# A change to a kernel

A Trainium2 kernel in Tile for eight cores. Each change is traced through the code before it is run; then its result is given, and at the end why.

## The inputs

From the reference program:

~~~python
kernel_name = 'mk_adj_resnorm_d4_adj_r2_6e0825'
~~~

The reference program's inputs, by name, type and shape, before any split over the cores:

~~~text
x: bfloat16 [8, 1024, 64]
adj: bfloat16 [1024, 1024]
L0_gnn_H: bfloat16 [1024, 64]
L0_gnn_W: bfloat16 [64, 64]
L0_gnn_W_ind: bfloat16 [64, 64]
L0_gnn_a_node: bfloat16 [64]
L0_gnn_a_gn: bfloat16 [64]
L0_gnn_a_ge: bfloat16 [64]
L0_gnn_fcW: bfloat16 [64, 128]
L0_gnn_fcb: bfloat16 [128]
L0_gnn_av: bfloat16 [128]
L1_gnn_Wh: bfloat16 [8, 64, 128]
L1_gnn_bh: bfloat16 [8, 128]
L1_gnn_W_out: bfloat16 [1024, 64]
L1_gnn_b_out: bfloat16 [64]
L2_gnn_intervention_value: bfloat16 [1, 64]
L2_gnn_W1: bfloat16 [64, 128]
L2_gnn_b1: bfloat16 [64]
L2_gnn_W2: bfloat16 [64, 64]
L2_gnn_b2: bfloat16 [64]
L3_gnn_W: bfloat16 [64, 64]
L3_gnn_a: bfloat16 [128]
~~~

## The kernel

This version passes the check below. Parts that the changes do not touch are left out, as marked.

~~~python
import numpy as np
import ml_dtypes
import concourse.bass as bass
import concourse.tile as tile
from concourse import mybir
F32 = mybir.dt.float32
BF = mybir.dt.bfloat16
ACT = mybir.ActivationFunctionType
ALU = mybir.AluOpType
AX = mybir.AxisListType
_N_CORES = 8
_GROUPS = [list(range(8))]
_SLOTS = 12
_NEG = -1.0e30
def input_shard_spec():
    return {"x": (("core_a", "core_b", "hbm"), None, None)}
def _windows():
    w = (1.0 + np.arange(1024)) ** -0.5
    w = w / w.mean()
    p = np.clip(0.00390625 * w[:, None] * w[None, :], 0.0, 1.0)
    np.fill_diagonal(p, 1.0)
    pg = np.stack([1.0 - np.prod(1.0 - p[g * 64:(g + 1) * 64], axis=0) for g in range(16)])
# ... lines 23 to 37 left out
_NB, _NBG, _LO, _WID, _TOP, _OFF, _SLT = _windows()
_WMAX = max(max(w) for w in _WID[:4])
_OKN = 651
_ALL = 127.5
def _constants():
    idx = np.arange(128)
    tri = np.tile(np.triu(np.ones((64, 64), np.float32)), (2, 1))
# ... lines 45 to 49 left out
    iota = np.tile(np.arange(256, dtype=np.float32), (128, 1))
    half = (idx[:, None] // 64 == np.arange(2)[None]).astype(np.float32)
    e63 = (idx[:, None] % 64 == 63).astype(np.float32)
# ... lines 53 to 59 left out
    return np.ascontiguousarray(np.concatenate(cols, 1)), offs
def kernel(tc, ins, outs):
    _emit(tc, ins, outs, None)
def _emit(tc, ins, outs, dbg):
    nc = tc.nc
    V, S, G, T = nc.vector, nc.scalar, nc.gpsimd, nc.tensor
    def mm(out, lhsT, rhs, start=True, stop=True):
        return T.matmul(out, lhsT, rhs, start=start, stop=stop, skip_group_check=True)
    from contextlib import ExitStack
    with ExitStack() as ctx:
        cp = ctx.enter_context(tc.sbuf_pool(name="consts", bufs=1))
        wp = ctx.enter_context(tc.sbuf_pool(name="work", bufs=1))
        rp = ctx.enter_context(tc.sbuf_pool(name="rot", bufs=2))
        pp = ctx.enter_context(tc.psum_pool(name="psum", bufs=1))
        def pa(name):
            return pp.tile([128, 1024], F32, name=name, tag="A", bufs=2)
        def pb(shape, name, dt=F32):
            return pp.tile(shape, dt, name=name, tag="B", bufs=3)
        def pc_(shape, name, dt=F32):
            return pp.tile(shape, dt, name=name, tag="C", bufs=1)
        home = {}
        def sb(shape, name, dt=BF, tag=None, pool=wp):
            tag = tag or name
            return home.setdefault(tag, pool).tile(shape, dt, name=name, tag=tag)
        def cb(shape, name, dt=BF, tag=None):
            return sb(shape, name, dt, tag, cp)
# ... lines 86 to 88 left out
        cst = cb([128, cnp.shape[1]], "cst")
        def cc(k, p0=0, p1=128):
            a, b = coff[k]
            return cst[p0:p1, a:b]
        def load(shape, name, src, eng=None, dt=BF):
            t_ = cb(shape, name, dt)
            (eng or nc.sync).dma_start(out=t_[:], in_=src)
            return t_
        col = lambda k: ins[k][:].rearrange("(p o) -> p o", o=1)
        row = lambda k: ins[k][:].rearrange("(o f) -> o f", o=1).to_broadcast([128, 64])
        eye = cb([128, 128], "eye")
        eye_d = nc.inline_tensor(np.eye(128).astype(ml_dtypes.bfloat16), name="keye")
        nc.sync.dma_start(out=eye[:], in_=eye_d[:, :])
        I128 = eye[:]
# ... lines 103 to 122 left out
        lod = nc.inline_tensor(np.tile(np.concatenate([np.array(_LO, np.float32).T.reshape(-1),
# ... lines 124 to 128 left out
        Wo = load([128, 8, 64], "Wo", ins["L1_gnn_W_out"][:, :].rearrange("(h d) f -> d h f", d=128))
        nc.gpsimd.dma_start(out=fcW[64:128, :], in_=ins["L0_gnn_fcW"][:, :])
        adjT = cb([128, 8, 1024], "adjT")
        for mt in range(8):
            nc.sync.dma_start_transpose(out=adjT[:, mt, :], in_=ins["adj"][:, mt * 128:(mt + 1) * 128])
        bo = load([128, 64], "bo", row("L1_gnn_b_out"), nc.gpsimd)
# ... lines 135 to 149 left out
        def okay(src, op, val, eng=None):
            sh = list(src.shape)
            n = int(np.prod(sh[1:]))
            o = okt[0:sh[0], okn[0]:okn[0] + n]
            if len(sh) == 3:
                o = o.rearrange("p (a b) -> p a b", a=sh[1])
            elif len(sh) == 4:
                o = o.rearrange("p (a b c) -> p a b c", a=sh[1], b=sh[2])
            (eng or G).tensor_scalar(o, src, val, None, op)
            okn[0] += n
# ... lines 160 to 167 left out
        def layernorm(pre, outs_, parts=2):
            n = 8 // parts
            for i in range(parts):
                c = slice(i * n, i * n + n)
                st = rp.tile([128, n, 6], F32, name="ln_st", tag="ln_st")
                ag = rp.tile([128, n, 2], F32, name="ln_ag", tag="ln_ag")
                for t in range(n):
                    V.bn_stats(st[:, t, :], pre[:, i * n + t, :])
                for t in range(n):
                    V.bn_aggr(ag[:, t, :], st[:, t, :])
                lnv = rp.tile([128, n], F32, name="ln_ln", tag="ln_ln")
                S.activation(lnv[:], ag[:, :, 1], ACT.Ln, bias=eps[:])
                rstd = rp.tile([128, n], F32, name="ln_rstd", tag="ln_rstd")
                S.activation(rstd[:], lnv[:], ACT.Exp, scale=-0.5)
                cent = rp.tile([128, n, 64], F32, name="ln_cent", tag="ln_cent")
                V.tensor_tensor(cent[:], pre[:, c, :], ag[:, :, 0:1].to_broadcast([128, n, 64]), ALU.subtract)
                for eng, o in outs_:
                    eng.tensor_tensor(o[:, c, :], cent[:], rstd[:, :, None].to_broadcast([128, n, 64]), ALU.mult)
        ps = pb([64, 1024], "ps_xT", BF)
# ... lines 187 to 193 left out
        ps = pb([128, 512], "ps_mT", BF)
# ... lines 195 to 198 left out
        ps = pb([64, 64], "ps_wt", BF)
        T.transpose(ps[:], Wx[:, 0:64], I64)
        WT = cb([64, 64], "WT")
        V.tensor_copy(WT[:], ps[:])
        ps = pb([64, 2], "ps_wa")
# ... lines 204 to 214 left out
        for mt in range(8):
            mm(prk_[:, mt, :], cc("triu"), mem[:, mt, :], start=mt == 0, stop=False)
        for mt in range(7):
# ... lines 218 to 223 left out
        iotaW = cb([128, _WMAX, 16], "iotaW")
        G.tensor_copy(iotaW[:], cc("iota")[:, 1:_WMAX + 1][:, :, None].to_broadcast([128, _WMAX, 16]))
        N_ = cb([128, _SLT], "Nmask")
        L_ = cb([128, _SLT], "Lsel")
        negc = cb([128, 1], "negc", F32)
        V.memset(negc[:], _NEG)
        G.memset(N_[:], _NEG)
        G.memset(L_[:], 0.0)
        iota1 = cc("iota")
        Sel = [None] * 8
        def selectors(t):
            W = max(_WID[t])
            if t < 4:
                sel = cb([128, W, 16], f"sel{t}")
                for w0, w1 in ((0, W // 2), (W // 2, W)):
                    V.tensor_tensor(sel[:, w0:w1, :], iotaW[:, w0:w1, :],
                                    kl[:, t:t + 1, :, :].rearrange("p o m g -> p o (m g)").to_broadcast([128, w1 - w0, 16]),
                                    ALU.is_equal)
                Sel[t] = [[sel[:, 0:_WID[t][mt], 2 * mt + hf] for hf in range(2)] for mt in range(8)]
                return
            sel = cb([128, sum(_WID[t]), 2], f"sel{t}")
            sl = []
            o = 0
            for mt in range(8):
                W = _WID[t][mt]
                for hf in range(2):
                    G.tensor_scalar(sel[:, o:o + W, hf], iota1[:, 1:W + 1], key[:, mt, 2 * t + hf:2 * t + hf + 1],
                                    None, ALU.is_equal)
                sl.append([sel[:, o:o + W, hf] for hf in range(2)])
                o += W
            Sel[t] = sl
        for t in (0, 1, 4, 5, 6, 7):
            selectors(t)
        bg.__exit__(None, None, None)
        ph = pa("ps_h")
# ... lines 259 to 281 left out
        for hf in range(2):
# ... lines 283 to 299 left out
        ps = pb([64, 128], "ps_heT", BF)
# ... lines 301 to 356 left out
        ps = pb([128, 512], "ps_oe", BF)
# ... lines 358 to 366 left out
        ps = pc_([128, 8, 64], "ps_whT", BF)
# ... lines 368 to 376 left out
        Wb = sb([128, 8, 2, 64], "Wb", BF, "G2")
        V.tensor_copy(Wb[:], W0[:])
        V.tensor_copy(Wb[:, :, :, 63], psb[:, :, None].to_broadcast([128, 8, 2]))
        ps = pc_([128, 8, 64], "ps_A")
# ... lines 381 to 384 left out
        Wp2 = cb([128, 8, 128], "Wp2")
        ps = pc_([128, 8, 128], "ps_wp", BF)
        for h in range(8):
            T.transpose(ps[:, h, :], Wb[:, h, :, :].rearrange("p a f -> p (a f)"), I128)
        S.activation(Wp2[:], ps[:], ACT.Copy)
        ps = pc_([128, 8, 64], "ps_B2")
        for h in range(8):
            mm(ps[:, h, :], Wb[:, h, :, :].rearrange("p a f -> p (a f)"), Wo[:, h, :])
        B2 = cb([128, 8, 65], "B2")
        S.activation(B2[:, :, 0:64], ps[:], ACT.Copy, scale=0.01)
        V.tensor_copy(B2[:, :, 64], cc("e63").to_broadcast([128, 8]))
        def gather(out, t, lhs, bk):
            started = set()
            for mt in range(8):
                W = _WID[t][mt]
                for hf in range(2):
                    lo = _LO[2 * t + hf][mt]
                    x0, x1_ = max(lo, bk * 512), min(lo + W, bk * 512 + 512)
                    if x0 < x1_:
                        mm(out[hf * 64:hf * 64 + 64, x0 - bk * 512:x1_ - bk * 512], lhs(mt, hf),
                           Sel[t][mt][hf][:, x0 - lo:x1_ - lo], start=hf not in started, stop=False)
                        started.add(hf)
        def tops(t):
            a, b = _TOP[2 * t], _TOP[2 * t + 1]
            return [(slice(0, 128), a)] if a == b else [(slice(0, 64), a), (slice(64, 128), b)]
        def neg(t):
            for bk in range((_NB[t] + 3) // 4):
                pn = pc_([128, 512], "ps_N")
                gather(pn, t, lambda mt, hf: adjT[:, mt, t * 128 + hf * 64:t * 128 + hf * 64 + 64], bk)
                for r, n in tops(t):
                    n = min(n - bk * 512, 512)
                    if n > 0:
                        o = _OFF[t] + bk * 512
                        S.activation(N_[r, o:o + n], pn[r, 0:n], ACT.Identity, scale=-_NEG, bias=negc[r, :])
# ... lines 419 to 426 left out
        for hf in range(2):
# ... lines 428 to 445 left out
        U = cb([128, 8, 65, 4], "U")
# ... lines 447 to 449 left out
        for t2 in range(4):
# ... lines 451 to 461 left out
            DA = rp.tile([128, 2, 2, 64, 4], BF, name="DA", tag="P", bufs=3)
            S.activation(DA[:].rearrange("p a b f k -> p (a b) k f"), pDv.rearrange("p a b k f -> p (a b) k f"), ACT.Copy)
            z = rp.tile([128, 2, 64, 4], BF, name="z", tag="z")
            V.tensor_tensor(z[:], DA[:, :, 0], beta[:, tq, None, :].to_broadcast([128, 2, 64, 4]), ALU.mult)
            V.tensor_tensor(z[:], z[:], DA[:, :, 1], ALU.add)
            E = rp.tile([128, 2, 64, 4], BF, name="E", tag="E")
# ... lines 468 to 476 left out
        for hf in range(2):
# ... lines 478 to 543 left out
        ps = pb([128, 8, 64], "ps_xaX", BF)
        for t in range(8):
            for hf in range(2):
                r = slice(hf * 64, hf * 64 + 64)
                xx_gate = T.transpose(ps[r, t, :], xa[r, t, :], eye[r, hf * 64:hf * 64 + 64])
        xaX = cb([128, 8, 64], "xaX")
        V.tensor_copy(xaX[:], ps[:])
        Q = cb([128, 8, 8, 64], "Q")
        def query(th, hh):
            pq = pa("ps_q")
            pqv = pq[:].rearrange("p (a t j) -> p a t j", a=4, t=4)
            for h in range(4):
                for hf in range(2):
                    r = slice(hf * 64, hf * 64 + 64)
                    mm(pqv[r, h], A2[r, 4 * hh + h, :], xaX[r, th * 4:th * 4 + 4, :], start=h % 2 == 0, stop=False)
            prod = rp.tile([128, 4, 4, 64], BF, name="prod", tag="P", bufs=3)
            V.tensor_tensor(prod[:], pqv, xaX[:, None, th * 4:th * 4 + 4, :].to_broadcast([128, 4, 4, 64]), ALU.mult)
            return th, hh, pq, prod
        def query2(th, hh, pq, prod):
            for a in range(2):
                mm(pq[:, a * 512:a * 512 + 512], cc("cneg"), prod[:, 2 * a:2 * a + 2].rearrange("p h t j -> p (h t j)"), start=False)
            S.activation(Q[:, th * 4:th * 4 + 4, 4 * hh:4 * hh + 4, :].rearrange("p t h j -> p h t j"),
                         pq[:].rearrange("p (a t j) -> p a t j", a=4, t=4), ACT.Copy)
        Vs = cb([128, _SLT // 128, 2, 64], "Vs")
        def keys(t):
            for bk in range((_NB[t] + 3) // 4):
                px = pc_([128, 512], "ps_x")
                gather(px, t, lambda mt, hf: xa[:, mt, :], bk)
                for r, n in tops(t):
                    n = min(n - bk * 512, 512)
                    if n > 0:
                        V.tensor_copy(L_[r, _OFF[t] + bk * 512:_OFF[t] + bk * 512 + n], px[r, 0:n])
            pv = pc_([128, _NB[t] * 128], "ps_V", BF)
            for b in range(_NB[t]):
                T.transpose(pv[:, b * 128:(b + 1) * 128], L_[:, _OFF[t] + b * 128:_OFF[t] + (b + 1) * 128], I128)
            V.tensor_copy(Vs[:, _OFF[t] // 128:_OFF[t] // 128 + _NB[t], :, :].rearrange("p b a f -> p (b a f)"), pv[:])
# ... lines 580 to 583 left out
        Uall = cb([128, 8, 8, 64], "Uall")
        rhA = cb([128, 8, 2, 4], "rhA", F32)
        c2A = cb([128, 8], "c2A", F32)
        units = []
        for t in range(8):
            nb = [_NBG[2 * t], _NBG[2 * t + 1]]
            lst = [(hf, b) for b in range(max(nb)) for hf in range(2) if b < nb[hf]]
            tiles = [lst[i:i + 2] for i in range(0, len(lst), 2)]
            for i, u in enumerate(tiles):
                units.append((t, u, i == len(tiles) - 1))
        pU = {}
        def scores(t, u):
            pS = pa("ps_S")
            for i, (hf, b) in enumerate(u):
                r = slice(hf * 64, hf * 64 + 64)
                q = slice(_OFF[t] + b * 128, _OFF[t] + (b + 1) * 128)
                mm(pS[:, i * 512:(i + 1) * 512], L_[r, q], Q[r, t, :, :].rearrange("p h j -> p (h j)"), stop=False)
            for i, (hf, b) in enumerate(u):
                r = slice(hf * 64, hf * 64 + 64)
                q = slice(_OFF[t] + b * 128, _OFF[t] + (b + 1) * 128)
                e = hf * 64
                mm(pS[:, i * 512:(i + 1) * 512].rearrange("p (h j) -> p h j", h=8), N_[r, q],
                   eye[r, e:e + 64][:, None, :].to_broadcast([64, 8, 64]), start=False)
            P = rp.tile([128, 1024], BF, name="P", tag="P", bufs=3)
            n = len(u) * 512
            S.activation(P[:, 0:n], pS[:, 0:n], ACT.Exp)
            return P
        def values(t, u, last, P):
            if t not in pU:
                pU[t] = pb([128, 512], "ps_U")
            for i, (hf, b) in enumerate(u):
                mm(pU[t][hf * 64:hf * 64 + 64, :], Vs[:, _OFF[t] // 128 + b, hf, :], P[:, i * 512:(i + 1) * 512],
                   start=b == 0, stop=b == _NBG[2 * t + hf] - 1)
            if last:
                V.tensor_copy(Uall[:, t, :, :].rearrange("p h j -> p (h j)"), pU.pop(t)[:])
        def hidden(t):
            pz = [pb([128, 8, 64], "ps_z") for _ in range(2)]
            for h in range(8):
                for hf in range(2):
                    r = slice(hf * 64, hf * 64 + 64)
                    mm(pz[hf][:, h, :], Wp2[r, h, :], Uall[r, t, h, :])
            R = rp.tile([128, 8, 2, 64], BF, name="R", tag="R", bufs=2)
            S.activation(R[:, :, 0, :], pz[0][:], ACT.Relu, scale=0.99)
            V.tensor_scalar(R[:, :, 1, :], pz[1][:], 0.0, 0.99, ALU.max, ALU.mult)
            pys = [pb([128, 4, 65], "ps_yh") for _ in range(2)]
            for h in range(8):
                for hf in range(2):
                    r = slice(hf * 64, hf * 64 + 64)
                    mm(pys[h // 4][r, h % 4, :], Uall[r, t, h, :], B2[r, h, :], start=h % 4 == 0, stop=False)
            for h in range(8):
                mm(pys[h // 4][:, h % 4, 0:64], R[:, h, :, :].rearrange("p a j -> p (a j)"), Wo[:, h, :], start=False)
            rh = rhA[:, t]
            yr = rp.tile([128, 2, 4, 64], BF, name="yr", tag="z")
            for a in range(2):
                V.reciprocal(rh[:, a], pys[a][:, :, 64])
                V.tensor_tensor(yr[:, a], pys[a][:, :, 0:64], rh[:, a, :, None].to_broadcast([128, 4, 64]), ALU.mult)
            ph_ = pb([128, 64], "ps_hacc")
            for h in range(8):
                mm(ph_[:], I128, yr[:, h // 4, h % 4, :], start=h == 0, stop=h == 7)
            V.tensor_copy(hb[:, t, :], ph_[:])
            V.tensor_tensor(V2[:, t, 0:64], ph_[:], bo[:], ALU.add)
        hb = cb([128, 8, 64], "hb", BF, "keyP")
        V2 = cb([128, 8, 65], "V2", BF, "hN")
        HK = cb([66, 1024], "HK", BF, "OHn")
        HQ = cb([66, 1024], "HQ", BF, "OHp")
        G.memset(V2[:, :, 64:65], 1.0)
        G.memset(HK[64:66, :], 1.0)
        def out_prologue(hf):
# ... lines 652 to 657 left out
            hx = rp.tile([128, 4, 66], BF, name="hx", tag="E")
# ... lines 659 to 666 left out
        def out_scores(nh, m2):
            pS = pa("ps_S2")
            cols = slice(nh * 512, nh * 512 + 512)
            for i in range(2):
                mt = 2 * m2 + i
                mm(pS[:, i * 512:i * 512 + 512], HK[:, mt * 128:(mt + 1) * 128], HQ[:, cols], stop=False)
                mm(pS[:, i * 512:i * 512 + 512], I128, negT[:, mt, cols], start=False)
            P = rp.tile([128, 2, 512], BF, name="P", tag="P", bufs=3)
            S.activation(P[:].rearrange("p a b -> p (a b)"), pS[:], ACT.Exp)
            return nh, m2, P
        pO = {}
        def out_values(nh, m2, P):
            if nh not in pO:
                pO[nh] = pb([128, 4, 65], "ps_O")
            for i in range(2):
                mt = 2 * m2 + i
                for t in range(4):
                    mm(pO[nh][:, t, :], P[:, i, t * 128:(t + 1) * 128], V2[:, mt, :],
                       start=m2 == 0 and i == 0 and t == 0, stop=mt == 7)
# ... lines 686 to 688 left out
        def out_finish(a):
            c = slice(a * 4, a * 4 + 4)
            V.reciprocal(ro[:, c], pO[a][:, :, 64])
            V.tensor_tensor(oo[:, c, :], pO[a][:, :, 0:64], ro[:, c, None].to_broadcast([128, 4, 64]), ALU.mult)
            V.scalar_tensor_tensor(oo[:, c, :], oo[:, c, :], 0.01, oo[:, c, :], ALU.mult, ALU.max)
            V.tensor_tensor(pre1[:, c, :], oo[:, c, :], x1[:, c, :], ALU.add)
        negT = adjN
# ... lines 696 to 700 left out
        for i, (t, u, last) in enumerate(units):
            P = scores(t, u)
# ... lines 703 to 789 left out
        V.tensor_copy(xb2[:, :, 1, :], xb2[:, :, 0, :])
        if dbg is not None and "x2" in dbg:
            nc.sync.dma_start(out=dbg["x2"][:, :].rearrange("(t p) f -> p t f", p=128), in_=x2[:])
        x2c_i = [None]
        def layer2(x2, xb2):
            ps = pb([128, 1024], "ps_x2T", BF)
            for t in range(8):
                T.transpose(ps[:, t * 128:(t + 1) * 128], xb2[:, t, :, :].rearrange("p a f -> p (a f)"), I128)
            vT = cb([128, 1024], "vT", BF, "xT")
            V.tensor_copy(vT[:], ps[:])
            V.tensor_copy(vT[0:64, 0:1], iv[:])
            x2c = cb([128, 8, 64], "x2c", F32)
            x2c_i[0] = G.tensor_tensor(x2c[:], x2[:], b2B[:, None, :].to_broadcast([128, 8, 64]), ALU.add)
            hT = None
            for step in range(3):
                pus = [pb([128, 4, 64], "ps_u") for _ in range(2)]
                for t in range(8):
                    if step == 0:
                        mm(pus[t // 4][:, t % 4, :], vT[0:64, t * 128:(t + 1) * 128], L2T[0:64, 1, :])
                    else:
                        r = slice((t // 4) * 64, (t // 4) * 64 + 64)
                        mm(pus[t // 4][:, t % 4, :], hT[r, (t % 4) * 128:(t % 4) * 128 + 128], L2M[r, 1, :])
                u = rp.tile([128, 8, 64], BF, name="u", tag="z")
                for a in range(2):
                    if step == 0:
                        V.tensor_copy(u[:, a * 4:a * 4 + 4, :], pus[a][:])
                    else:
                        V.tensor_tensor(u[:, a * 4:a * 4 + 4, :], pus[a][:], uc[:, None, :].to_broadcast([128, 4, 64]), ALU.add)
                ph = pb([128, 512], "ps_h2")
                for hf in range(2):
                    r = slice(hf * 64, hf * 64 + 64)
                    if step == 0:
                        mm(ph[r, :], L2T[r, 0, :], vT[r, hf * 512:hf * 512 + 512], stop=False)
                    else:
                        mm(ph[r, :], L2M[r, 0, :], hT[r, :], stop=False)
                for mt in range(8):
                    for hf in range(2):
                        mm(ph[hf * 64:hf * 64 + 64, :], u[:, mt, :], adjT[:, mt, hf * 512:hf * 512 + 512], start=False, stop=mt == 7)
                hT = rp.tile([128, 512], BF, name="hT", tag="E")
                S.activation(hT[:], ph[:], ACT.Relu, bias=(b1f if step == 0 else b1e)[:])
            pvs = [pb([128, 4, 64], "ps_v") for _ in range(2)]
            for t in range(8):
                r = slice((t // 4) * 64, (t // 4) * 64 + 64)
                mm(pvs[t // 4][:, t % 4, :], hT[r, (t % 4) * 128:(t % 4) * 128 + 128], L2T[r, 2, :])
            pre = sb([128, 8, 64], "pre2", F32, "pre")
            for a in range(2):
                V.tensor_tensor(pre[:, a * 4:a * 4 + 4, :], pvs[a][:], x2c[:, a * 4:a * 4 + 4, :], ALU.add)
            return pre
        pre = layer2(x2, xb2)
        with tc.issue_after(x2c_i[0].ins):
            for mt in range(8):
                G.tensor_tensor(negT[:, mt, :], negT[:, mt, :], adjT[:, mt, :], ALU.mult)
        xb3 = cb([128, 8, 64], "xb3", BF, "maskP")
        layernorm(pre[:], [(V, xb3[:])])
        if dbg is not None and "x3" in dbg:
            d3 = sb([128, 8, 64], "d3", F32, "fc")
            V.tensor_copy(d3[:], xb3[:])
            nc.sync.dma_start(out=dbg["x3"][:, :].rearrange("(t p) f -> p t f", p=128), in_=d3[:])
        ps = pb([64, 1024], "ps_x3T", BF)
# ... lines 849 to 853 left out
        for hf in range(2):
# ... lines 855 to 869 left out
        with tc.high_priority(-400):
# ... lines 871 to 874 left out
            okay(ro[:], ALU.is_gt, 1e-30)
            pcc = pc_([128, 8, 4, 2], "ps_cc")
            for t in range(8):
                for h2 in range(4):
                    mm(pcc[:, t, h2, :], Q[:, t, 2 * h2:2 * h2 + 2, :].rearrange("p h j -> p (h j)"), eye[:, 63:128:64])
            ccs = sb([128, 64], "ccs", F32, "gej")
            S.activation(ccs[:], pcc[:].rearrange("p a b c -> p (a b c)"), ACT.Copy)
            okay(ccs[:], ALU.is_lt, -30.0)
        Wh3 = sb([128, 8, 65], "Wh3")
        G.memset(Wh3[:, :, 64:65], 1.0)
        V.tensor_copy(Wh3[:, :, 0:64].rearrange("p (a t) f -> p a t f", a=2), pwv[:, :, :, 0:64])
        px = pb([128, 8, 64], "ps_x3r", BF)
        x3v = x3T[:].rearrange("f (p t) -> f t p", t=8)
        for t in range(8):
            x3r_i = T.transpose(px[:, t, :], x3v[:, t, :], I64)
        x3r = sb([128, 8, 64], "x3r", F32, "fd")
        S.activation(x3r[:], px[:], ACT.Copy)
        pbin = pc_([128, 128], "ps_bin")
        pO = [pb([128, 4, 65], "ps_O3") for _ in range(2)]
        for mt in range(8):
            P3 = rp.tile([128, 1024], BF, name="P3", tag="P", bufs=3)
# ... lines 896 to 898 left out
            for t in range(8):
                mm(pO[t // 4][:, t % 4, :], P3v[:, t, :], Wh3[:, mt, :], start=mt == 0 and t % 4 == 0, stop=mt == 7)
            if mt < 7:
              with tc.issue_after(x3r_i.ins):
                for m in (mt, 7)[:1 + (mt == 6)]:
                    for c in range(8):
                        dd = negT[:, m, c * 128:(c + 1) * 128]
                        mm(pbin[:], dd, dd, start=m == 0 and c == 0, stop=m == 7 and c == 7)
        bin_ = sb([128, 128], "bin_", F32, "pd_")
        V.tensor_tensor(bin_[:], pbin[:], I128, ALU.mult)
        okay(bin_[:], ALU.is_le, 0.0)
        assert okn[0] == _OKN, okn
# ... lines 911 to 938 left out
        def slow():
            def gat_rows(KT, hN_, D, nt, An):
                pS = pa("ps_gs")
                for c in range(2):
                    mm(pS[:, c * 512:c * 512 + 512], KT[:, nt * 128:nt * 128 + 128], KT[:, c * 512:c * 512 + 512])
                sc = sb([128, 1024], "gs_s", F32, "sel0")
                V.tensor_tensor(sc[:], pS[:], An[:, nt, :], ALU.mult)
                zz = sb([128, 1024], "gs_z", BF, "sel2")
                V.tensor_scalar(zz[:], sc[:], 0.0, -1e16, ALU.is_equal, ALU.mult)
                V.tensor_tensor(sc[:], sc[:], zz[:], ALU.add)
                return attend(sc, [hN_[:, mt, 0:D] for mt in range(8)], D)
            def attend(sc, vals, D):
                mx = sb([128, 1], "gs_m", F32)
                V.reduce_max(mx[:], sc[:], axis=AX.X)
                V.tensor_scalar(mx[:], mx[:], -1.0, None, ALU.mult)
                den = sb([128, 1], "gs_d", F32)
                Pf = rp.tile([128, 1024], BF, name="Pf", tag="P", bufs=3)
                S.activation(Pf[:], sc[:], ACT.Exp, bias=mx[:], accum_out=den[:])
                pt = pb([128, 1024], "ps_gT", BF)
                for mt in range(8):
                    T.transpose(pt[:, mt * 128:mt * 128 + 128], Pf[:, mt * 128:mt * 128 + 128], I128)
                PT = rp.tile([128, 1024], BF, name="PT", tag="P", bufs=3)
                V.tensor_copy(PT[:], pt[:])
                pn = pb([128, 128], "ps_gn")
                for mt in range(8):
                    mm(pn[:, 0:D], PT[:, mt * 128:mt * 128 + 128], vals[mt], start=mt == 0, stop=mt == 7)
                rd = sb([128, 1], "gs_r", F32)
                V.reciprocal(rd[:], den[:])
                return pn, rd
            def turned(tiles, name, tag, n=64):
                pt = pb([n, 1024], "ps_tu", BF)
                for t in range(8):
                    T.transpose(pt[:, t * 128:t * 128 + 128], tiles[t], I128)
                o = cb([n, 1024], name, BF, tag)
                V.tensor_copy(o[:], pt[:])
                return o
            def elu(dst, src, tmp):
                V.tensor_scalar(tmp, src, 0.0, None, ALU.min)
                S.activation(tmp, tmp, ACT.Exp)
                V.tensor_scalar(dst, src, 0.0, None, ALU.max)
                V.scalar_tensor_tensor(dst, tmp, -1.0, dst, ALU.add, ALU.add)
            def masked(dst, sc, mk, neg_, tmp):
                V.tensor_scalar(tmp, mk, 1.0, neg_, ALU.subtract, ALU.mult)
                V.tensor_tensor(dst, sc, mk, ALU.mult)
                V.tensor_tensor(dst, dst, tmp, ALU.add)
            def rows_of(view):
                An = cb([128, 8, 1024], "An", BF, "adjN")
                for t in range(8):
                    pt = pb([128, 1024], "ps_An", BF)
                    for mt in range(8):
                        T.transpose(pt[:, mt * 128:mt * 128 + 128], view(t, mt), I128)
                    V.tensor_copy(An[:, t, :], pt[:])
                return An
# ... lines 992 to 1001 left out
            sl = sb([64, 1024], "s_sl", F32, "sel0")
            V.tensor_scalar(sl[:], pS[0:64, :], 0.2, None, ALU.mult)
            V.tensor_tensor(sl[:], sl[:], pS[0:64, :], ALU.max)
            tm = sb([64, 1024], "s_tm", F32, "Nmask")
            masked(sl[:], sl[:], mkT[:], 1e9, tm[:])
            mx = sb([128, 1], "gs_m", F32)
            V.reduce_max(mx[0:64], sl[:], axis=AX.X)
            V.tensor_scalar(mx[0:64], mx[0:64], -1.0, None, ALU.mult)
            den = sb([128, 1], "gs_d", F32)
# ... lines 1011 to 1018 left out
            alT = rp.tile([128, 8, 64], BF, name="s_alT", tag="z")
# ... lines 1020 to 1060 left out
            agB = sb([128, 64, 64], "s_agB", BF, "Uall")
            for e0 in range(0, 64, 16):
                pS = pa("ps_sB")
                for e in range(16):
                    ec = sb([64, 128], "s_ec", BF, "heb")
# ... lines 1066 to 1069 left out
            for t in range(8):
# ... lines 1071 to 1081 left out
                S.activation(lt[:], sg[:, 1, :], ACT.Tanh, scale=0.5, bias=hg[:, t:t + 1])
                V.tensor_scalar(lt[:], lt[:], 0.5, 0.5, ALU.mult, ALU.add)
                for c in range(4):
                    es = slice(c * 16, c * 16 + 16)
                    d = sb([128, 16, 64], "s_d", F32, "Nmask")
                    m = sb([128, 16, 64], "s_m", F32, "Lsel")
                    V.tensor_tensor(d[:], hs[:, t:t + 1, 0:64].to_broadcast([128, 16, 64]), agB[:, es, :], ALU.subtract)
                    V.tensor_tensor(d[:], d[:], lt[:, es, None].to_broadcast([128, 16, 64]), ALU.mult)
                    V.tensor_tensor(d[:], d[:], agB[:, es, :], ALU.add)
                    elu(d[:], d[:], m[:])
                    V.tensor_tensor(d[:], d[:], lc[:, es, None].to_broadcast([128, 16, 64]), ALU.mult)
                    gp = sb([128, 64], "s_gp", F32, "s_t64")
                    V.reduce_sum(gp[:], d[:].rearrange("p e f -> p f e"), axis=AX.X)
                    if c == 0:
                        V.tensor_copy(gs[:, t, :], gp[:])
                    else:
                        V.tensor_tensor(gs[:, t, :], gs[:, t, :], gp[:], ALU.add)
            ys = cb([128, 8, 65], "s_y", BF, "Vs")
            G.memset(ys[:, :, 64:65], 1.0)
            pw_ = pb([128, 8, 64], "ps_sy")
            for t in range(8):
                mm(pw_[:, t, :], xTs[:, t * 128:t * 128 + 128], Wind[:])
            V.tensor_copy(ys[:, :, 0:64], pw_[:])
            prs = rp.tile([128, 8, 2, 64], BF, name="s_pair", tag="E")
# ... lines 1106 to 1176 left out
            w3s = rp.tile([128, 8, 64], BF, name="s_w3", tag="z")
# ... lines 1178 to 1192 left out
            for t in range(8):
# ... lines 1194 to 1197 left out
                V.tensor_scalar(sc[:], pS[:], e1s[:, t:t + 1], None, ALU.add)
                V.scalar_tensor_tensor(sc[:], sc[:], 0.2, sc[:], ALU.mult, ALU.max)
                m3 = sb([128, 1024], "s_m3", BF, "sel2")
                V.tensor_scalar(m3[:], An3[:, t, :], 0.0, None, ALU.is_gt)
                tm3 = sb([128, 1024], "s_tm3", F32, "Nmask")
                masked(sc[:], sc[:], m3[:], 9e15, tm3[:])
                pn, rd = attend(sc, [w3s[:, mt, :] for mt in range(8)], 64)
                V.tensor_scalar(oS[:, t, :], pn[:, 0:64], rd[:], None, ALU.mult)
            es_ = sb([128, 8, 64], "s_es", F32, "fb")
            elu(oS[:], oS[:], es_[:])
# ... lines 1208 to 1211 left out
        with tc.If(redo > 0, preferred_fallthrough_block=False):
            slow()
        if dbg is not None:
            nc.sync.dma_start(out=dbg["o"][:, :].rearrange("(p t) f -> p (t f)", p=128), in_=xo[:])
            return
        every = Q[:].rearrange("p t h j -> p t (h j)")
        with tc.collective(replica_groups=_GROUPS, shared_outs=[every], sems=1) as cl:
            (recv,) = cl.sems
            cl.remote_dma_broadcast_einops(every, xo[:], remote_sem=recv, repeat="R p f -> S p R f")
            cl.wait_inc(recv, 16, acquire=[every])
        nc.sync.dma_start(out=outs[0][:, :, :].rearrange("r (p t) f -> p r (t f)", p=128), in_=every)
~~~

## The check

Each version is built for the chip and then run in the instruction-level simulator with its race detector on. The run must end, and the outputs must be finite and agree with the reference within bounds. A version can fail by a data race, a semaphore race, a deadlock, NaN or inf, wrong values, a read of memory that it has not written, or a refusal by the build. The simulator fills memory that was never written with NaN and refuses most reads of bytes that still belong to an earlier tile. Tile gives a tile its slot at its first write; tiles of one tag take their slots in the order in which the code first writes them, while other ready work may be reordered; a deadlock over slots is found when the kernel is built.

## Change 1, to the kernel above

~~~diff
--- before.py
+++ after.py
@@ -223,12 +223,11 @@
         V.tensor_copy(kl[:].rearrange("p t m g -> p m t g"), key[:].rearrange("p m (t g) -> p m t g", g=2))
         iotaW = cb([128, _WMAX, 16], "iotaW")
         G.tensor_copy(iotaW[:], cc("iota")[:, 1:_WMAX + 1][:, :, None].to_broadcast([128, _WMAX, 16]))
-        N_ = cb([128, _SLT], "Nmask")
-        L_ = cb([128, _SLT], "Lsel")
+        LN = cb([128, 2, _SLT], "LN")
+        QQ = cb([128, 8, 2, 8, 64], "QQ")
         negc = cb([128, 1], "negc", F32)
         V.memset(negc[:], _NEG)
-        G.memset(N_[:], _NEG)
-        G.memset(L_[:], 0.0)
+        G.memset(LN[:], 0.0)
         iota1 = cc("iota")
         Sel = [None] * 8
         def selectors(t):
@@ -252,7 +251,13 @@
                 sl.append([sel[:, o:o + W, hf] for hf in range(2)])
                 o += W
             Sel[t] = sl
-        for t in (0, 1, 4, 5, 6, 7):
+        for t in (0, 1, 4, 5):
+            selectors(t)
+        for hf in range(2):
+            r = slice(64 - hf * 64, 128 - hf * 64)
+            for t in range(8):
+                G.tensor_copy(QQ[r, t, hf, :, :], eye[r, r][:, None, :].to_broadcast([64, 8, 64]))
+        for t in (6, 7):
             selectors(t)
         bg.__exit__(None, None, None)
         ph = pa("ps_h")
@@ -387,13 +392,7 @@
         for h in range(8):
             T.transpose(ps[:, h, :], Wb[:, h, :, :].rearrange("p a f -> p (a f)"), I128)
         S.activation(Wp2[:], ps[:], ACT.Copy)
-        ps = pc_([128, 8, 64], "ps_B2")
-        for h in range(8):
-            mm(ps[:, h, :], Wb[:, h, :, :].rearrange("p a f -> p (a f)"), Wo[:, h, :])
-        B2 = cb([128, 8, 65], "B2")
-        S.activation(B2[:, :, 0:64], ps[:], ACT.Copy, scale=0.01)
-        V.tensor_copy(B2[:, :, 64], cc("e63").to_broadcast([128, 8]))
-        def gather(out, t, lhs, bk):
+        def gather(out, t, lhs, bk, swap=False):
             started = set()
             for mt in range(8):
                 W = _WID[t][mt]
@@ -401,21 +400,20 @@
                     lo = _LO[2 * t + hf][mt]
                     x0, x1_ = max(lo, bk * 512), min(lo + W, bk * 512 + 512)
                     if x0 < x1_:
-                        mm(out[hf * 64:hf * 64 + 64, x0 - bk * 512:x1_ - bk * 512], lhs(mt, hf),
+                        o = (64 - hf * 64) if swap else hf * 64
+                        mm(out[o:o + 64, x0 - bk * 512:x1_ - bk * 512], lhs(mt, hf),
                            Sel[t][mt][hf][:, x0 - lo:x1_ - lo], start=hf not in started, stop=False)
                         started.add(hf)
-        def tops(t):
-            a, b = _TOP[2 * t], _TOP[2 * t + 1]
-            return [(slice(0, 128), a)] if a == b else [(slice(0, 64), a), (slice(64, 128), b)]
         def neg(t):
             for bk in range((_NB[t] + 3) // 4):
                 pn = pc_([128, 512], "ps_N")
-                gather(pn, t, lambda mt, hf: adjT[:, mt, t * 128 + hf * 64:t * 128 + hf * 64 + 64], bk)
-                for r, n in tops(t):
-                    n = min(n - bk * 512, 512)
+                gather(pn, t, lambda mt, hf: adjT[:, mt, t * 128 + hf * 64:t * 128 + hf * 64 + 64], bk, True)
+                for hf in range(2):
+                    r = slice(64 - hf * 64, 128 - hf * 64)
+                    n = min(_TOP[2 * t + hf] - bk * 512, 512)
+                    o = _OFF[t] + bk * 512
                     if n > 0:
-                        o = _OFF[t] + bk * 512
-                        S.activation(N_[r, o:o + n], pn[r, 0:n], ACT.Identity, scale=-_NEG, bias=negc[r, :])
+                        S.activation(LN[r, hf, o:o + n], pn[r, 0:n], ACT.Identity, scale=-_NEG, bias=negc[r, :])
         for t in range(2):
             neg(t)
         g2.__exit__(None, None, None)
@@ -548,7 +546,6 @@
                 xx_gate = T.transpose(ps[r, t, :], xa[r, t, :], eye[r, hf * 64:hf * 64 + 64])
         xaX = cb([128, 8, 64], "xaX")
         V.tensor_copy(xaX[:], ps[:])
-        Q = cb([128, 8, 8, 64], "Q")
         def query(th, hh):
             pq = pa("ps_q")
             pqv = pq[:].rearrange("p (a t j) -> p a t j", a=4, t=4)
@@ -562,27 +559,39 @@
         def query2(th, hh, pq, prod):
             for a in range(2):
                 mm(pq[:, a * 512:a * 512 + 512], cc("cneg"), prod[:, 2 * a:2 * a + 2].rearrange("p h t j -> p (h t j)"), start=False)
-            S.activation(Q[:, th * 4:th * 4 + 4, 4 * hh:4 * hh + 4, :].rearrange("p t h j -> p h t j"),
-                         pq[:].rearrange("p (a t j) -> p a t j", a=4, t=4), ACT.Copy)
+            for hf in range(2):
+                r = slice(hf * 64, hf * 64 + 64)
+                for a in range(2):
+                    o = QQ[r, th * 4 + 2 * a:th * 4 + 2 * a + 2, hf, 4 * hh:4 * hh + 4, :].rearrange("p t h j -> p h t j")
+                    i_ = pq[:].rearrange("p (a t j) -> p a t j", a=4, t=4)[r, :, 2 * a:2 * a + 2, :]
+                    if hf == 0:
+                        S.activation(o, i_, ACT.Copy)
+                    else:
+                        V.tensor_copy(o, i_)
         Vs = cb([128, _SLT // 128, 2, 64], "Vs")
         def keys(t):
             for bk in range((_NB[t] + 3) // 4):
                 px = pc_([128, 512], "ps_x")
                 gather(px, t, lambda mt, hf: xa[:, mt, :], bk)
-                for r, n in tops(t):
-                    n = min(n - bk * 512, 512)
+                for hf in range(2):
+                    r = slice(hf * 64, hf * 64 + 64)
+                    n = min(_TOP[2 * t + hf] - bk * 512, 512)
+                    o = _OFF[t] + bk * 512
                     if n > 0:
-                        V.tensor_copy(L_[r, _OFF[t] + bk * 512:_OFF[t] + bk * 512 + n], px[r, 0:n])
-            pv = pc_([128, _NB[t] * 128], "ps_V", BF)
-            for b in range(_NB[t]):
-                T.transpose(pv[:, b * 128:(b + 1) * 128], L_[:, _OFF[t] + b * 128:_OFF[t] + (b + 1) * 128], I128)
-            V.tensor_copy(Vs[:, _OFF[t] // 128:_OFF[t] // 128 + _NB[t], :, :].rearrange("p b a f -> p (b a f)"), pv[:])
+                        V.tensor_copy(LN[r, hf, o:o + n], px[r, 0:n])
+            lst = [(b, hf) for b in range(_NB[t]) for hf in range(2) if b < _NBG[2 * t + hf]]
+            for c in range(0, len(lst), 8):
+                part = lst[c:c + 8]
+                pv = pc_([128, 8, 64], "ps_V")
+                for i, (b, hf) in enumerate(part):
+                    mm(pv[:, i, :], LN[:, hf, _OFF[t] + b * 128:_OFF[t] + (b + 1) * 128], eye[:, hf * 64:hf * 64 + 64])
+                o = (_OFF[t] // 128) * 2 + c
+                V.tensor_copy(Vs[:].rearrange("p b a f -> p (b a) f")[:, o:o + len(part), :], pv[:, 0:len(part), :])
         keys(0)
         q0_, q1_ = query(0, 0), query(0, 1)
         query2(*q0_)
         query2(*q1_)
-        Uall = cb([128, 8, 8, 64], "Uall")
-        rhA = cb([128, 8, 2, 4], "rhA", F32)
+        rhA = cb([128, 8, 4, 2], "rhA", F32)
         c2A = cb([128, 8], "c2A", F32)
         units = []
         for t in range(8):
@@ -595,53 +604,43 @@
         def scores(t, u):
             pS = pa("ps_S")
             for i, (hf, b) in enumerate(u):
-                r = slice(hf * 64, hf * 64 + 64)
                 q = slice(_OFF[t] + b * 128, _OFF[t] + (b + 1) * 128)
-                mm(pS[:, i * 512:(i + 1) * 512], L_[r, q], Q[r, t, :, :].rearrange("p h j -> p (h j)"), stop=False)
-            for i, (hf, b) in enumerate(u):
-                r = slice(hf * 64, hf * 64 + 64)
-                q = slice(_OFF[t] + b * 128, _OFF[t] + (b + 1) * 128)
-                e = hf * 64
-                mm(pS[:, i * 512:(i + 1) * 512].rearrange("p (h j) -> p h j", h=8), N_[r, q],
-                   eye[r, e:e + 64][:, None, :].to_broadcast([64, 8, 64]), start=False)
+                mm(pS[:, i * 512:(i + 1) * 512], LN[:, hf, q], QQ[:, t, hf, :, :].rearrange("p h j -> p (h j)"))
             P = rp.tile([128, 1024], BF, name="P", tag="P", bufs=3)
             n = len(u) * 512
             S.activation(P[:, 0:n], pS[:, 0:n], ACT.Exp)
             return P
         def values(t, u, last, P):
-            if t not in pU:
-                pU[t] = pb([128, 512], "ps_U")
+            first = t not in pU
+            if first:
+                pU[t] = pb([128, 4, 2, 64], "ps_U")
             for i, (hf, b) in enumerate(u):
-                mm(pU[t][hf * 64:hf * 64 + 64, :], Vs[:, _OFF[t] // 128 + b, hf, :], P[:, i * 512:(i + 1) * 512],
-                   start=b == 0, stop=b == _NBG[2 * t + hf] - 1)
-            if last:
-                V.tensor_copy(Uall[:, t, :, :].rearrange("p h j -> p (h j)"), pU.pop(t)[:])
+                for hp in range(4):
+                    mm(pU[t][:, hp, hf, :], P[:, i * 512 + hp * 128:i * 512 + hp * 128 + 128],
+                       Vs[:, _OFF[t] // 128 + b, hf, :], start=first and i == 0 and hp == 0, stop=False)
         def hidden(t):
+            pu = pU.pop(t)
+            V.reciprocal(rhA[:, t], pu[:, :, :, 63])
+            un = rp.tile([128, 4, 2, 64], BF, name="un", tag="z")
+            V.tensor_tensor(un[:], pu[:], rhA[:, t, :, :, None].to_broadcast([128, 4, 2, 64]), ALU.mult)
+            pt = pb([128, 512], "ps_uT", BF)
+            for hp in range(4):
+                T.transpose(pt[:, hp * 128:hp * 128 + 128], un[:, hp, :, :].rearrange("p a f -> p (a f)"), I128)
+            ut = rp.tile([128, 8, 64], BF, name="ut", tag="E")
+            V.tensor_copy(ut[:].rearrange("p h j -> p (h j)"), pt[:])
             pz = [pb([128, 8, 64], "ps_z") for _ in range(2)]
             for h in range(8):
                 for hf in range(2):
                     r = slice(hf * 64, hf * 64 + 64)
-                    mm(pz[hf][:, h, :], Wp2[r, h, :], Uall[r, t, h, :])
+                    mm(pz[hf][:, h, :], Wp2[r, h, :], ut[r, h, :])
             R = rp.tile([128, 8, 2, 64], BF, name="R", tag="R", bufs=2)
-            S.activation(R[:, :, 0, :], pz[0][:], ACT.Relu, scale=0.99)
-            V.tensor_scalar(R[:, :, 1, :], pz[1][:], 0.0, 0.99, ALU.max, ALU.mult)
-            pys = [pb([128, 4, 65], "ps_yh") for _ in range(2)]
+            S.activation(R[:, :, 0, :], pz[0][:], ACT.Prelu, alpha=0.01)
+            V.scalar_tensor_tensor(R[:, :, 1, :], pz[1][:], 0.01, pz[1][:], ALU.mult, ALU.max)
+            py = pb([128, 64], "ps_y1")
             for h in range(8):
-                for hf in range(2):
-                    r = slice(hf * 64, hf * 64 + 64)
-                    mm(pys[h // 4][r, h % 4, :], Uall[r, t, h, :], B2[r, h, :], start=h % 4 == 0, stop=False)
-            for h in range(8):
-                mm(pys[h // 4][:, h % 4, 0:64], R[:, h, :, :].rearrange("p a j -> p (a j)"), Wo[:, h, :], start=False)
-            rh = rhA[:, t]
-            yr = rp.tile([128, 2, 4, 64], BF, name="yr", tag="z")
-            for a in range(2):
-                V.reciprocal(rh[:, a], pys[a][:, :, 64])
-                V.tensor_tensor(yr[:, a], pys[a][:, :, 0:64], rh[:, a, :, None].to_broadcast([128, 4, 64]), ALU.mult)
-            ph_ = pb([128, 64], "ps_hacc")
-            for h in range(8):
-                mm(ph_[:], I128, yr[:, h // 4, h % 4, :], start=h == 0, stop=h == 7)
-            V.tensor_copy(hb[:, t, :], ph_[:])
-            V.tensor_tensor(V2[:, t, 0:64], ph_[:], bo[:], ALU.add)
+                mm(py[:], R[:, h, :, :].rearrange("p a j -> p (a j)"), Wo[:, h, :], start=h == 0, stop=h == 7)
+            V.tensor_copy(hb[:, t, :], py[:])
+            V.tensor_tensor(V2[:, t, 0:64], py[:], bo[:], ALU.add)
         hb = cb([128, 8, 64], "hb", BF, "keyP")
         V2 = cb([128, 8, 65], "V2", BF, "hN")
         HK = cb([66, 1024], "HK", BF, "OHn")
@@ -790,7 +789,7 @@
         V.tensor_copy(xb2[:, :, 1, :], xb2[:, :, 0, :])
         if dbg is not None and "x2" in dbg:
             nc.sync.dma_start(out=dbg["x2"][:, :].rearrange("(t p) f -> p t f", p=128), in_=x2[:])
-        x2c_i = [None]
+        x2c_i, v_i = [None], [None]
         def layer2(x2, xb2):
             ps = pb([128, 1024], "ps_x2T", BF)
             for t in range(8):
@@ -830,7 +829,7 @@
             pvs = [pb([128, 4, 64], "ps_v") for _ in range(2)]
             for t in range(8):
                 r = slice((t // 4) * 64, (t // 4) * 64 + 64)
-                mm(pvs[t // 4][:, t % 4, :], hT[r, (t % 4) * 128:(t % 4) * 128 + 128], L2T[r, 2, :])
+                v_i[0] = mm(pvs[t // 4][:, t % 4, :], hT[r, (t % 4) * 128:(t % 4) * 128 + 128], L2T[r, 2, :])
             pre = sb([128, 8, 64], "pre2", F32, "pre")
             for a in range(2):
                 V.tensor_tensor(pre[:, a * 4:a * 4 + 4, :], pvs[a][:], x2c[:, a * 4:a * 4 + 4, :], ALU.add)
@@ -839,6 +838,12 @@
         with tc.issue_after(x2c_i[0].ins):
             for mt in range(8):
                 G.tensor_tensor(negT[:, mt, :], negT[:, mt, :], adjT[:, mt, :], ALU.mult)
+        pbin = pc_([128, 128], "ps_bin")
+        with tc.issue_after(v_i[0].ins):
+            for m in range(8):
+                for c in range(8):
+                    dd = negT[:, m, c * 128:(c + 1) * 128]
+                    mm(pbin[:], dd, dd, start=m == 0 and c == 0, stop=m == 7 and c == 7)
         xb3 = cb([128, 8, 64], "xb3", BF, "maskP")
         layernorm(pre[:], [(V, xb3[:])])
         if dbg is not None and "x3" in dbg:
@@ -876,7 +881,9 @@
             pcc = pc_([128, 8, 4, 2], "ps_cc")
             for t in range(8):
                 for h2 in range(4):
-                    mm(pcc[:, t, h2, :], Q[:, t, 2 * h2:2 * h2 + 2, :].rearrange("p h j -> p (h j)"), eye[:, 63:128:64])
+                    for hf in range(2):
+                        mm(pcc[:, t, h2, hf:hf + 1], QQ[:, t, hf, 2 * h2:2 * h2 + 2, :].rearrange("p h j -> p (h j)"),
+                           eye[:, hf * 64 + 63:hf * 64 + 64])
             ccs = sb([128, 64], "ccs", F32, "gej")
             S.activation(ccs[:], pcc[:].rearrange("p a b c -> p (a b c)"), ACT.Copy)
             okay(ccs[:], ALU.is_lt, -30.0)
@@ -889,7 +896,6 @@
             x3r_i = T.transpose(px[:, t, :], x3v[:, t, :], I64)
         x3r = sb([128, 8, 64], "x3r", F32, "fd")
         S.activation(x3r[:], px[:], ACT.Copy)
-        pbin = pc_([128, 128], "ps_bin")
         pO = [pb([128, 4, 65], "ps_O3") for _ in range(2)]
         for mt in range(8):
             P3 = rp.tile([128, 1024], BF, name="P3", tag="P", bufs=3)
@@ -898,12 +904,6 @@
             P3v = P3[:].rearrange("m (p t) -> m t p", t=8)
             for t in range(8):
                 mm(pO[t // 4][:, t % 4, :], P3v[:, t, :], Wh3[:, mt, :], start=mt == 0 and t % 4 == 0, stop=mt == 7)
-            if mt < 7:
-              with tc.issue_after(x3r_i.ins):
-                for m in (mt, 7)[:1 + (mt == 6)]:
-                    for c in range(8):
-                        dd = negT[:, m, c * 128:(c + 1) * 128]
-                        mm(pbin[:], dd, dd, start=m == 0 and c == 0, stop=m == 7 and c == 7)
         bin_ = sb([128, 128], "bin_", F32, "pd_")
         V.tensor_tensor(bin_[:], pbin[:], I128, ALU.mult)
         okay(bin_[:], ALU.is_le, 0.0)
@@ -1002,7 +1002,7 @@
             sl = sb([64, 1024], "s_sl", F32, "sel0")
             V.tensor_scalar(sl[:], pS[0:64, :], 0.2, None, ALU.mult)
             V.tensor_tensor(sl[:], sl[:], pS[0:64, :], ALU.max)
-            tm = sb([64, 1024], "s_tm", F32, "Nmask")
+            tm = sb([64, 1024], "s_tm", F32, "LN")
             masked(sl[:], sl[:], mkT[:], 1e9, tm[:])
             mx = sb([128, 1], "gs_m", F32)
             V.reduce_max(mx[0:64], sl[:], axis=AX.X)
@@ -1058,7 +1058,7 @@
             mm(pp_[:, 2, :], hT3[:, 2, :], hT3[:, 1, 0:64])
             sg = sb([128, 2, 64], "s_sg", F32, "ps_")
             V.tensor_copy(sg[:], pp_[:, 1:3, :])
-            agB = sb([128, 64, 64], "s_agB", BF, "Uall")
+            agB = QQ[:, 4:8].rearrange("p t a h j -> p (t a h) j")
             for e0 in range(0, 64, 16):
                 pS = pa("ps_sB")
                 for e in range(16):
@@ -1083,20 +1083,20 @@
                 V.tensor_scalar(lt[:], lt[:], 0.5, 0.5, ALU.mult, ALU.add)
                 for c in range(4):
                     es = slice(c * 16, c * 16 + 16)
-                    d = sb([128, 16, 64], "s_d", F32, "Nmask")
-                    m = sb([128, 16, 64], "s_m", F32, "Lsel")
-                    V.tensor_tensor(d[:], hs[:, t:t + 1, 0:64].to_broadcast([128, 16, 64]), agB[:, es, :], ALU.subtract)
-                    V.tensor_tensor(d[:], d[:], lt[:, es, None].to_broadcast([128, 16, 64]), ALU.mult)
-                    V.tensor_tensor(d[:], d[:], agB[:, es, :], ALU.add)
-                    elu(d[:], d[:], m[:])
-                    V.tensor_tensor(d[:], d[:], lc[:, es, None].to_broadcast([128, 16, 64]), ALU.mult)
+                    dm = sb([128, 2, 16, 64], "s_d", F32, "LN")
+                    d, m = dm[:, 0], dm[:, 1]
+                    V.tensor_tensor(d, hs[:, t:t + 1, 0:64].to_broadcast([128, 16, 64]), agB[:, es, :], ALU.subtract)
+                    V.tensor_tensor(d, d, lt[:, es, None].to_broadcast([128, 16, 64]), ALU.mult)
+                    V.tensor_tensor(d, d, agB[:, es, :], ALU.add)
+                    elu(d, d, m)
+                    V.tensor_tensor(d, d, lc[:, es, None].to_broadcast([128, 16, 64]), ALU.mult)
                     gp = sb([128, 64], "s_gp", F32, "s_t64")
-                    V.reduce_sum(gp[:], d[:].rearrange("p e f -> p f e"), axis=AX.X)
+                    V.reduce_sum(gp[:], d.rearrange("p e f -> p f e"), axis=AX.X)
                     if c == 0:
                         V.tensor_copy(gs[:, t, :], gp[:])
                     else:
                         V.tensor_tensor(gs[:, t, :], gs[:, t, :], gp[:], ALU.add)
-            ys = cb([128, 8, 65], "s_y", BF, "Vs")
+            ys = cb([128, 8, 65], "s_y", BF, "U")
             G.memset(ys[:, :, 64:65], 1.0)
             pw_ = pb([128, 8, 64], "ps_sy")
             for t in range(8):
@@ -1199,7 +1199,7 @@
                 V.scalar_tensor_tensor(sc[:], sc[:], 0.2, sc[:], ALU.mult, ALU.max)
                 m3 = sb([128, 1024], "s_m3", BF, "sel2")
                 V.tensor_scalar(m3[:], An3[:, t, :], 0.0, None, ALU.is_gt)
-                tm3 = sb([128, 1024], "s_tm3", F32, "Nmask")
+                tm3 = sb([128, 1024], "s_tm3", F32, "LN")
                 masked(sc[:], sc[:], m3[:], 9e15, tm3[:])
                 pn, rd = attend(sc, [w3s[:, mt, :] for mt in range(8)], 64)
                 V.tensor_scalar(oS[:, t, :], pn[:, 0:64], rd[:], None, ALU.mult)
@@ -1214,7 +1214,7 @@
         if dbg is not None:
             nc.sync.dma_start(out=dbg["o"][:, :].rearrange("(p t) f -> p (t f)", p=128), in_=xo[:])
             return
-        every = Q[:].rearrange("p t h j -> p t (h j)")
+        every = QQ[:, 0:4].rearrange("p t a h j -> p (t a) (h j)")
         with tc.collective(replica_groups=_GROUPS, shared_outs=[every], sems=1) as cl:
             (recv,) = cl.sems
             cl.remote_dma_broadcast_einops(every, xo[:], remote_sem=recv, repeat="R p f -> S p R f")
~~~

### Trace

1. The hunks in order.
   - Hunk 1: tags "Nmask" and "Lsel" become `LN` [128, 2, _SLT]. `QQ` [128,8,2,8,64] is new. The fill is 0, with no `_NEG` fill.
   - Hunk 2: sixteen GpSimd copies of `eye` go into `QQ`.
   - Hunk 3: `ps_B2` and `B2` go.
   - Hunk 4: `gather` gains `swap`, `tops` goes, and `neg` writes `LN`.
   - Hunks 5 and 6: `Q` and `Uall` go. `query2` and `keys` write `QQ`, `LN` and `Vs`. `rhA` becomes [128,8,4,2].
   - Hunk 7: `scores`, `values` and `hidden` are rewritten (PSUM tags A and B, rotating tags z and E).
   - Hunks 8 to 13: `pbin` (tag C) moves up before the layernorm, and `pcc` reads `QQ`.
   - The rest: tags in `slow` are renamed, and `agB` and `every` become slices of `QQ`.

2. Space. `QQ` takes 8·2·8·64·2 = 16384 bytes per partition. `Q` and `Uall` gave 8192 each and `B2` gave 1040. `LN` equals the two tiles it replaces. The net change is minus 1040 bytes, so nothing grows.

3. The halves of `LN`.
   - `neg` has `r = slice(64 - hf * 64, 128 - hf * 64)`. For hf=0 it writes rows 64:128 of `LN[:,0]`; for hf=1 it writes rows 0:64 of `LN[:,1]`.
   - `gather(..., True)` puts hf=0 at `o = 64` and hf=1 at 0, so the source and destination partitions of the activation agree.
   - `keys` writes the other half, `r = slice(hf * 64, hf * 64 + 64)`. The halves are disjoint, and the memset covers the rest.

4. Do pad columns past `_TOP`, now 0 instead of -1e30, add weight?
   - There the score is 0 and exp gives 1. The key rows of `LN` are 0 in those columns, so the matching `Vs` row is 0, column 63 (the denominator) included.
   - The contribution to `pU` is therefore 0·1 in every column. Closed by `G.memset(LN[:], 0.0)` together with the denominator being read from `pu[:, :, :, 63]`.

5. `scores` contracts 128 rows in one matmul.
   - For hf=0, rows 0:64 are keys times `QQ[0:64, t, 0]`, which `query2` writes. Rows 64:128 are the mask times `eye[r, r]`, identity for each of 8 heads.
   - For hf=1 the roles swap, and the eye copies use `r` = 0:64. Every row of `QQ[:, t, hf]` has a writer for all t: the eye loop runs `range(8)`, and `query2` covers th·4+2a..+2 for heads 4hh..+4.
   - Each unit entry owns one 512-column bank with its own start. The sum equals the old pair of matmuls.

6. `query2` reads `pq` on ScalarE for rows 0:64 and on VectorE for rows 64:128. The Trainium skill's PSUM page says different quadrants of one bank may be accessed together, so no collision arises. Each operand has three free dimensions.

7. `Vs` placement.
   - `lst` drops (b, hf) where b is at or past `_NBG`, yet the store is contiguous from `(_OFF[t] // 128) * 2 + c`. With counts 5 and 4 the list has 9 entries: eight land at flat 0 to 7 and (4,0) at 8, which is right.
   - A count smaller for hf=0, or differing by two, would misplace an entry. The weights `(1.0 + np.arange(1024)) ** -0.5` fall with the index, so the earlier group should have the larger count. Expected sizes for groups 0 and 1 come to about 555 and 354.
   - The margin added is in `_windows`, left out, so a difference of two at t=0 is not excluded, nor shown.
   - In `pv`, mask rows meet zeros of `eye[:, hf * 64:hf * 64 + 64]`; -1e30·0 is finite.

8. `values`: the tile is [128,4,2,64], one 2 KiB bank.
   - Only the very first matmul has start, which clears the bank's bits over all four quadrants. The next seven of that unit find clear bits on their own columns and overwrite; later blocks accumulate. That is the idiom for several groups in one bank.
   - Output rows are (head of pair, j) and columns are f.

9. `hidden`, first half. `un` is `pu` times the reciprocal, with one PSUM tensor input. The transpose of `un[:, hp]` gives rows hf·64+f and columns hp·128 + (h%2)·64 + j, so `ut` in (h j) order is right. Row 63 becomes 1, which applies the bias row in `Wp2`. `pz` is then the normalised pre-activation.

10. `hidden`, the leaky step. The lines are `S.activation(R[:, :, 0, :], pz[0][:], ACT.Prelu, alpha=0.01)` and `V.scalar_tensor_tensor(R[:, :, 1, :], pz[1][:], 0.01, pz[1][:], ALU.mult, ALU.max)`.
   - Is the second legal? `pz` comes from `pb`, in PSUM, and it is given as both tensor inputs.
   - The Trainium skill's PSUM page states that a VectorE instruction may take at most one tensor input from PSUM, and that a second is read as zeros with no error. Its exceptions (pointer scalars, match pairs) do not cover this opcode.
   - The result is then max(0.01·z, 0): z = 1 gives 0.01 instead of 1, and z = -1 gives 0 instead of -0.01.
   - The removed code used `V.tensor_scalar(R[:, :, 1, :], pz[1][:], 0.0, 0.99, ...)`, one PSUM input. `slow` does its leaky step as a multiply into `sl` followed by `V.tensor_tensor(sl[:], sl[:], pS[0:64, :], ALU.max)`, again one.

11. How far that reaches. `R[:, h]` is the stationary operand of `py`, so the 64 rows of hf=1 in every t are wrong: half of all nodes. `py` goes to `hb` and `V2`, then to the output attention, `oo` and `pre1`. No later line recomputes them unless `redo` fires, and no printed `okay` tests `R` or `py`.

12. Slots of tag B. `pU[t]` now lives until `hidden(t)`.
   - With `pU[t+1]` also open, `pt` takes the third slot. `pU[t]` is freed once `un` is written and `pt` once `ut` is, so both `ps_z` tiles fit, and then `ps_y1`.
   - A lag of two groups would leave only one slot for the two `ps_z` tiles. The calls of `hidden` are in left-out lines, so nothing is claimed.

13. Tag C, one slot. `pbin` is now written before `pcc` and read by `bin_` after `pcc` in code.
   - `pcc` waits for the release of `pbin`. `bin_` needs only `pbin`, `I128` and tag "pd_", and nothing printed makes it depend on `pcc`. Other ready work may pass the blocked matmuls, so no cycle follows.
   - `pcc` itself picks row hf·64+63 of `QQ[:, t, hf]`, the query half, which is right.

14. `every` is `QQ[:, 0:4]` as [128, 8, 512], the old shape. `agB` is `QQ[:, 4:8]` as [128, 64, 64]. Tag "LN" holds `s_d` at 8192 bytes.

15. Weighing. The certain departure is step 10: both tensor inputs of one VectorE instruction lie in PSUM. By the stated behaviour it builds and gives wrong values on half the rows. A refusal at build is the other way it could show, and a simulator that ignores the rule would let it pass. The window question of step 7 ranks below. The forecast is wrong values.

Verdict before the run: it gives wrong values (chance of passing: 34 in 100).

### Result

The version was refused by the build.

~~~text
AssertionError: scalar_tensor_tensor: in0 and in1 cannot both be in PSUM; an instruction reads at most one non-scalar input from PSUM (copy one to SBUF first)
~~~

## Trying a fix

Step 10 found it: in the message, in0 and in1 are both `pz[1][:]`, a PSUM tile. The repair needs one PSUM input per instruction. A scaled copy in `R`, then a max, keeps this half on VectorE. No other printed line repeats the slip.

~~~diff
--- before.py
+++ after.py
@@ -636,5 +636,6 @@
             R = rp.tile([128, 8, 2, 64], BF, name="R", tag="R", bufs=2)
             S.activation(R[:, :, 0, :], pz[0][:], ACT.Prelu, alpha=0.01)
-            V.scalar_tensor_tensor(R[:, :, 1, :], pz[1][:], 0.01, pz[1][:], ALU.mult, ALU.max)
+            V.tensor_scalar(R[:, :, 1, :], pz[1][:], 0.01, None, ALU.mult)
+            V.tensor_tensor(R[:, :, 1, :], R[:, :, 1, :], pz[1][:], ALU.max)
             py = pb([128, 64], "ps_y1")
             for h in range(8):
~~~

The first instruction reads only `pz[1]`, the second reads `R` in SBUF and `pz[1]`, so the build's rule holds and the leaky value is right up to bf16 rounding. No tile is added. The refusal stopped the build inside `hidden`, so later faults may have been hidden: the tag B slots with `pU[t]` kept until `hidden(t)`, the early `pbin` in tag C, and the contiguous placement in `Vs`. A pass is likelier than not. Chance of passing: 70 in 100.

The patched version stopped with an error in the simulator.

~~~text
concourse.bass_interp.WorkerFailure: Worker process crashed during simulation: 1 (exit code 1), 2 (exit code 1), 3 (exit code 1), 4 (exit code 1), 5 (exit code 1), 6 (exit code 1), 7 (exit code 1), 8 (exit code 1)
Worker 1 raised NotImplementedError: the simulator doesn't model ACTIVATE function Prelu
(The other workers' errors are in this exception's `raised`, and on stderr.)
~~~

### A second try, on top of the first

The first fault is gone: the version now builds and reaches the simulator, where another fault shows that the refusal had hidden. All eight workers exit with code 1, and worker 1 names the reason: the simulator does not model the ACTIVATE function Prelu. The other workers' errors are not printed. The only printed use is `S.activation(R[:, :, 0, :], pz[0][:], ACT.Prelu, alpha=0.01)` in `hidden`, which the change put in place of `ACT.Relu` with scale 0.99. A repair has to supply max(z, 0.01·z) for this half from modelled operations. `ACT.Copy` with `scale=0.01` is one: the removed `B2` line used it in the passing version. A VectorE max with `pz[0]` then completes it, with one PSUM input. Going back to Relu at 0.99 would also need the removed linear term of `B2`, and so undo more of the change.

~~~diff
--- before.py
+++ after.py
@@ -635,5 +635,6 @@
                     mm(pz[hf][:, h, :], Wp2[r, h, :], ut[r, h, :])
             R = rp.tile([128, 8, 2, 64], BF, name="R", tag="R", bufs=2)
-            S.activation(R[:, :, 0, :], pz[0][:], ACT.Prelu, alpha=0.01)
+            S.activation(R[:, :, 0, :], pz[0][:], ACT.Copy, scale=0.01)
+            V.tensor_tensor(R[:, :, 0, :], R[:, :, 0, :], pz[0][:], ALU.max)
             V.tensor_scalar(R[:, :, 1, :], pz[1][:], 0.01, None, ALU.mult)
             V.tensor_tensor(R[:, :, 1, :], R[:, :, 1, :], pz[1][:], ALU.max)
~~~

Both halves now hold max(z, 0.01·z) from operations that the passing version already used, each with at most one PSUM input. Tile orders the max after the copy, and `pz[0]` keeps its slot until the max has read it. No slot deadlock appeared when the kernel was built. What stays open is in the values: the placement in `Vs` when the counts of a pair differ by two, and bf16 rounding of `un` and `R` against the bounds. Chance of passing: 77 in 100.

The patched version passed the check.

The run confirms both mends: the build accepts the one-PSUM-input forms and the simulator runs without Prelu, with values within bounds; the patched version was not run on a chip. The first try removes the PSUM fault itself. The second computes the same leaky step without Prelu, up to bf16 rounding, so it only goes round a gap in the simulator; no fault of Prelu on a chip has been shown. Together they give up the single-instruction leaky step of each half and ScalarE's sole handling of half 0, and they round 0.01·z to bf16 before the max. Whether `slow()` ran is not shown, so its values are not proven. No other printed place needs the mend.

## Why change 1 failed

Two limits decide this case. The first is that an instruction reads at most one non-scalar input from PSUM. The build's assertion states it, and the Trainium skill's PSUM page gives the same limit for VectorE. Both inputs came from `pb`, so the build could see the fault before anything ran.

The second is the simulator's own: every ACTIVATE function that the run executes has to be one that it models. Its error states this for the function that the change brought into half 0 of `R`. That line had a single PSUM input, so the first rule never touched it, and it showed only once the build went through. The second try only quiets the check here; the message says nothing of the chip.

Before the change neither limit was met. Half 0 used `ACT.Relu`, half 1 used `V.tensor_scalar` with one PSUM tensor and two immediates, and `B2` supplied the linear term through the matmuls into `pys`.

On a chip. The build refuses this version, so no program exists and nothing reaches a chip.

The trace in hindsight. Step 10 reached the right line and the right rule, but took "a second is read as zeros with no error" as describing this check; that rule describes the chip. Step 15 then ranked a build refusal as merely "the other way it could show" and forecast wrong values.

The check lists "a refusal by the build" among the ways to fail, and the memory space of both operands is known when the instruction is built. That made a refusal the better forecast, although the printed code does not show the assertion itself.

Step 10 also quoted the `ACT.Prelu` line without asking whether the simulator models that function. No printed line of the kernel before the change uses it, so it deserved a doubt of its own; the run after the first try stopped there.

Step 10's worked values and step 11's spread of wrong values describe a run that never took place. The 34 in 100 for passing sat badly with a departure called certain.

Step 7's worry, that `Vs` entries would be misplaced, did not fail the check: the patched version keeps that packing unchanged. Steps 12 and 13 likewise concern code that passed.

To carry over. When a change gives a VectorE instruction two tensor inputs, look up the pool of both tensor inputs; if both are PSUM tiles and the opcode is not one of the page's exceptions (match pairs), forecast a build refusal, even where a page says that the chip reports nothing. When a change brings in an activation function that the passing kernel does not use, ask separately whether the simulator models it.
